# A change to a kernel

A Trainium2 kernel in raw Bass. Each change is traced through the code before it is run; then its result is given, and at the end why.

## The inputs

From the reference program:

~~~python
kernel_name = 'mk_macaron_d1_jaxref_r8_3e8491'
~~~

The reference program's inputs, by name, type and shape:

~~~text
L0_attn_x: float32 [8, 256, 256]
L0_attn_wq_idx: float32 [256, 2048]
L0_attn_wk_idx: float32 [256, 128]
L0_attn_w_iw: float32 [256, 16]
L0_attn_wq: float32 [256, 2048]
L0_attn_wk: float32 [256, 128]
L0_attn_wv: float32 [256, 128]
L0_attn_wo: float32 [2048, 256]
L0_ffn_gate_w: float32 [256, 8]
L0_ffn_w_gate: float32 [8, 256, 176]
L0_ffn_w_up: float32 [8, 256, 176]
L0_ffn_w_down: float32 [8, 176, 256]
L0_ffn_sw_gate: float32 [256, 352]
L0_ffn_sw_up: float32 [256, 352]
L0_ffn_sw_down: float32 [352, 256]
~~~

## The kernel

This version passes the check below. Parts that the changes do not touch are left out, as marked.

~~~python
import numpy as np
import concourse.bass as bass
import concourse.mybir as mybir
from collections import Counter
from contextlib import ExitStack
T = 2048
D = 256
DW = D + 2
NG = 4
GT = 512
NH = 16
NE = 8
HE = 176
NT = 39
NX = 7
BLOCK = 2432
PLACES = ([4608 + BLOCK * e for e in range(8)], [0, 2432, 4864, 8192, 10624, 13056, 16384, 18816])
ROOM = 2176
SPARE = NE * ROOM
CLEAR = 9
CLEARS = -(-(SPARE // 128 + 1) // CLEAR)
BATCHES = (((0, 1), (2, 3)), ((0, 1), (2,), (3,)))
NEG = -1e30
MARK = -3e38
SCALE = float(128) ** -0.5
EPS = 1e-5
TILES = [(b, h, 384 * b + 128 * h, 128 * (h + 1)) for b in range(2) for h in range(2)]
def order():
    def bring(*names):
        return [("bring", q) for q in names]
    def split(eh, el, *names):
        return [("split", q, eh, el) for q in names]
    def high(*names):
        return [("hi", q, "act") for q in names]
    def low(*names):
        return [("lo", q, "dve") for q in names]
    def lifts(*names):
        return [("lift", q) for q in names if q[3]]
    def centre(key, g, at, *engines):
        k = 4 // len(engines)
        return [("centre", key, g, at, eng, k * i, k) for i, eng in enumerate(engines)]
    def part(n, q):
        return ("ex", n, q // 2, q % 2)
    def scatters(n, *groups):
        return [st for r in range(2) for g in groups for st in
                [("tag", n, g)] * r + [("scatter", n, i, r) for i in range(4 * g, 4 * g + 4)]]
    def marks(n, *groups):
        return [("mark", n, g, 0) for g in groups]
    def spread(n, g, r):
        return [("scatter", n, i, r) for i in range(4 * g, 4 * g + 4)]
# ... lines 51 to 80 left out
    def prefetch(n):
        return [("fetch", n, j) for j in range(NX - 1)]
# ... lines 83 to 100 left out
    def fill1(s, late):
        if (s, late) == (1, 0):
            yield ("tables", 0)
        elif (s, late) == (2, 0):
            yield from [("zfill", 0), ("offs", 0, 7)]
        o, p, q = (0, 0, 2, 4, 6, 8, 11, 14, 16, 16)[s:s + 3]
        if late:
            yield from low(*parts[p:min(q, 9)]) + split("act", "dve", *parts[max(p, 9):max(q, 9)])
        else:
            yield from lifts(*parts[o:p])
        if (s, late) == (7, 1):
            yield from prefetch(0)
    yield from shared(0, [0, 2], fill1, 1)
    def fill2(j):
        names = [("sm", 1)] + [("wqi", k) for k in range(4)]
        if j >= 6 and j % 4 == 2:
            i = (j - 6) // 4
            if i and i <= len(names):
                yield from split("pool", "pool", names[i - 1])
            if i < len(names):
                yield from bring(names[i])
    yield from sparse(0, fill2)
    def weigh(name):
        return bring(name) + split("pool", "pool", name)
# ... lines 125 to 172 left out
    def begin_topk(g):
        left.extend((what, g, b, r) for b in range(2) for what, r in [("best", r) for r in range(4)] + [("mask", 0)])
        return [("causal", g, 0), ("causal", g, 1)]
    def drip(k):
        out = left[:k]
        del left[:k]
        return out
    nextq = [0]
    def ahead_to(U):
        while nextq[0] <= min(U, 63):
            yield ("q", nextq[0])
            nextq[0] += 1
# ... lines 185 to 347 left out
    def fill5(s, late):
        if late and s in (1, 2, 3):
            yield from sums[(0, 0, 1, 4, 6)[s]:(0, 1, 4, 6)[s]]
    yield from shared(1, [3], fill5)
    yield from sums[6:]
def buffer(key, g):
    return {"m0": (0, 1, 2, 3), "a": (1, 1, 1, 1), "q": (4, 4, 4, 4), "m1": (1, 5, 0, 6)}[key][g]
def slot(key, g):
    return {"m0": (0, 1, 2, 3), "a": (0, 1, 1, 1), "q": (0, 0, 0, 1), "m1": (4, 5, 0, 1)}[key][g]
def turned(which, g):
    return "q" if which and g in (1, 2) else "a"
def task(st):
    n, g, i = st[1:4]
    return 3 * ((0, 3, 1, 2), (0, 1, 2, 3))[n][g] + i
# ... lines 362 to 420 left out
    def __init__(self, e):
        self.e, self.had = e, {}
    def wait_ge(self, sem, value):
        if value > self.had.get(sem.name, 0):
            self.e.wait_ge(sem, value)
            self.had[sem.name] = value
def macaron_kernel(nc, x, cst_in, row_in, gw_in, wsh_in, wex_in, wqi_in, ws_in, wiw_in, wq_in, wo_in, out):
# ... lines 428 to 432 left out
    ALU = mybir.AluOpType
    ACT = mybir.ActivationFunctionType
    AX = mybir.AxisListType
# ... lines 436 to 438 left out
    with ctx:
        def sb(name, shape, dt=f32, stack=ctx):
            return stack.enter_context(nc.sbuf_tensor(name, shape, dt))
        def dram(name, shape, dt=f32):
            return nc.dram_tensor(name, shape, dt, kind="Internal").ap()
        def carve(arena, o, shape):
            v = arena[:, o:o + int(np.prod(shape))]
            if len(shape) == 2:
                v = v.rearrange("p (a b) -> p a b", b=shape[1])
            elif len(shape) == 3:
                v = v.rearrange("p (a b c) -> p a b c", b=shape[1], c=shape[2])
            return v
        def f(ap):
            return ap.bitcast(f32)
        X = sb("X", [128, 16, D])
        with ExitStack() as fs:
            XN23 = sb("XN23", [128, 2, 4, DW], f32, fs)
        with ExitStack() as fs:
            RAW = sb("RAW", [128, 31232], f32, fs)
        RT = sb("RT", [128, 7168], f32r)
        RR = sb("RR", [128, 24064], f32r)
        R1 = RR[:, 0:21504]
        RAWT, RAWR = RAW[:, 0:7168], RAW[:, 7168:31232]
        stage = sb("stage", [128, 2, 768])
# ... lines 463 to 468 left out
        SEL = sb("SEL", [128, 16, NE], bf16)
        TOT = sb("TOT", [128, 4, NE], bf16)
        XI = sb("XI", [128, 2, 16], u32)
        IDX = sb("IDX", [128, 8], u32)
# ... lines 473 to 475 left out
        PA = sb("PA", [128, 2816])
        ROW = sb("ROW", [128, 120])
        st6 = sb("st", [128, 16, 6])
        mv = sb("mv", [128, 16, 2])
        nt = sb("nt", [128, 16, 4])
        PS = [ctx.enter_context(nc.psum_tensor(f"ps{i}", [128, 512], f32)) for i in range(8)]
        XG = [dram(f"xg{n}", [SPARE + 128, DW]) for n in range(2)]
        YR = [dram(f"yr{n}", [2 * T + 128 * NT, D]) for n in range(2)]
        XN = carve(PA, 0, (4, DW))
        small = {}
        b = 4 * DW
        for name, shape in (("LG", (16, NE)), ("O1", (16, NE)), ("O2", (16, NE)), ("EX", (16, NE)), ("MS", (16, NE)),
                            ("T1", (16, NE)), ("T2", (16, NE)), ("m1", (16,)), ("m2", (16,)), ("k1", (16,)), ("m1x", (16,)),
                            ("ts8", (NE,)), ("NTI", (NE,)), ("NTF", (NE,)), ("BE", (NE,)), ("IB", (NE,)), ("DE", (NE,)),
                            ("ST2", (NE,)), ("OC", (2,)), ("MM", (NE, NE)), ("gw", (2, NE)), ("wiw", (2, NH)),
                            ("upper", (128,))):
            small[name] = carve(PA, b, shape)
            b += int(np.prod(shape))
        OFF, ROWS, CNTR = (PA[0:1, b + 40 * k:b + 40 * k + num].bitcast(i32) for k, num in enumerate((NT, NT, NE)))
        assert b + 88 <= 2816
        LG, O1, O2, EX, MS, T1, T2, m1, m2, k1, m1x, ts8, NTI, NTF, BE, IB, DE, ST2, OC, MM, gw, wiw, upper = small.values()
        less, first, wt = ROW[:, 0:64], ROW[:, 64:72], ROW[:, 72:80]
        steps, pcol, p128 = [ROW[:, 80:88], ROW[:, 88:96]], ROW[:, 96:97], ROW[:, 97:98]
        token = ROW[:, 98:114]
        class Work:
            def __init__(self, FA, RA):
                F = lambda o, *shape: carve(FA, o, shape)
                self.XF = F(1536, DW)
                self.YS = F(5 * DW, 4, D)
                self.back = F(0, 4, D)
                o = 5 * DW + 4 * D
                self.SM, self.TM = F(o, 2, GT), F(o + 1024, 2, GT)
                self.S, self.G = F(o, 2, 176), F(o + 352, 2, 256)
                self.XS = [F(DW * k + (o + 864 - 5 * DW if k > 4 else 0), DW) for k in range(NX)]
                self.GH, self.GL = carve(RA, 0, (3, GT)), carve(RA, 1536, (3, GT))
                self.XTH, self.XTL = carve(RA, 0, (3, D)), carve(RA, 768, (3, D))
                self.GTH, self.GTL = carve(RA, 1536, (2, D)), carve(RA, 2048, (2, D))
        with ExitStack() as fs:
            M0 = Work(sb("FA1", [128, 4362], f32, fs), sb("RA1", [128, 3072], f32r, fs))
        with ExitStack() as fs:
            A = lambda name, shape, dt=f32: sb(name, shape, dt, fs)
            SP = A("SP", [128, 2, 2, 384])
            W = [PA[:, 2048:2816], A("W", [128, 768])]
            PTH = R1[:, 16384:17152].rearrange("p (h n) -> p h n", h=2)
            PTL = R1[:, 17152:17920].rearrange("p (h n) -> p h n", h=2)
            OH, OL = R1[:, 17920:18432], R1[:, 18432:18944]
            QIH = R1[:, 18944:19200].rearrange("p (b n) -> p b n", b=2)
            QIL = R1[:, 19200:19456].rearrange("p (b n) -> p b n", b=2)
            QH = R1[:, 19456:20480].rearrange("p (r b n) -> p r b n", r=4, b=2)
            QL = R1[:, 20480:21504].rearrange("p (r b n) -> p r b n", r=4, b=2)
            QF = A("QF", [128, 4, 2, 128])
            KF = A("KF", [128, 2, 128])
            KH, KL = A("KH", [128, GT], f32r), A("KL", [128, GT], f32r)
            VH, VL = A("VH", [128, 4, 128], f32r), A("VL", [128, 4, 128], f32r)
            M8 = A("M8", [128, 4, 8])
            NB, SM, RC = (A(q, [128, 2, 4]) for q in ("NB", "SM", "RC"))
            R = A("R", [128, 2, 384])
            with ExitStack() as gs:
                KIH, KIL = sb("KIH", [128, GT], f32r, gs), sb("KIL", [128, GT], f32r, gs)
                IW = sb("IW", [128, 4, NH], f32, gs)
            with ExitStack() as gs:
                K2 = sb("K2", [128, 4, DW], f32, gs)
            I, IM = PA[:, 0:768], PA[:, 768:1536]
            KIF, QIF = carve(PA, 1536, (2, 128)), carve(PA, 1792, (2, 128))
        with ExitStack() as fs:
            FA = sb("FA", [128, 4362], f32, fs)
            M1 = Work(FA, sb("RA", [128, 3072], f32r, fs))
        MOE = [M0, M1]
        BLANK = [M0.XF[:, 0:DW], stage[:, 0, 0:DW]]
        IDLE = stage[:, 1, 0:256].bitcast(bf16)
        LT = [stage[0:2 * NE, 0, 0:GT], stage[0:2 * NE, 1, 256:256 + GT]]
        SHELF = [stage[:, 0, :], stage[:, 1, :]]
        NORMED = [XN, xn, XN23[:, 0], XN23[:, 1], carve(stage[:].rearrange("p a b -> p (a b)"), 0, (4, D)),
                  K2, carve(FA, 0, (4, DW))]
        BACK = [[M0.back, XN[:, :, 0:D]], [carve(RAWR, 1024 * k, (4, D)) for k in range(8)]]
        SLOTS = [(xh[:, k], xl[:, k]) for k in range(2)]
        SLOTS += [(carve(a_, o, (2, GT)), carve(a_, o + 1024, (2, GT)))
                  for a_, o in ((RT, 2064), (RT, 4112), (RT, 4608), (RR, 21504))]
        names = ["x0", "x1", "x2", "x3", "ident", "upper", "gw", "iwl", "row", "full0", "full1", *(f"raw{i}" for i in range(19)), "hi_act", "hi_pool", "lifted",
                 "lo_dve", "lo_pool", "ones", "upperb", "blank", "rstd", "xn_dve", "xn_act", "xt", "xh",
                 "ghi", "gates", "warm", "turnable", "gate", "selected", "cnt", "xi", "cntr", "offc", "offp", "off", "shifted", "expd", "raised", "idx",
                 "weights", "marked", *(f"sct{g}" for g in range(4)), "zf",
                 "gu", "gh",
                 "gl", "down", "xres", "tx", "xth", "hid", "sil", "tg", "gth", "sink", "kproj", "kf", "kh", "val",
                 "vr", "vh", "vl", "iwp", "qip", "qif", "qih", "lgp", "relu", "acc", "causal", "bias", "qp", "qf", "qh",
                 "sc", "exp", "rc", "scaled", "pt", "pth", "ov", "oh", "y", "dve", "pool",
                 *(f"bank{k}" for k in range(8)), *(f"xs{k}" for k in range(NX)), *(f"yst{k}" for k in range(4)),
                 *(f"back{k}" for k in range(8)), *(f"gain{g}" for g in range(4)), *(f"out{g}" for g in range(4))]
        S = {q: ctx.enter_context(nc.semaphore(f"s_{q}")) for q in names}
        block = ctx.enter_context(nc.Block())
        def weight(name):
            what, k = name[0], name[-1]
            if what == "sm":
                return ws_in[:, 256 * k:256 * k + 256], 256, (RR[:, 23552:24064] if k == 2 else
                                                              RT[:, 6144 + 512 * k:6656 + 512 * k])
            if what == "sh":
                return wsh_in[k], 768, (RR, RT)[name[1]][:, 1536 * k:1536 * k + 1536]
            if what == "ex":
                _, n, e, p = name
                w, o = (704, 0) if p == 0 else (512, 704)
                a = PLACES[n][e] + 2 * o
                return wex_in[e][:, o:o + w], w, RR[:, a:a + 2 * w]
            if what == "wqi":
                return wqi_in[k], 512, (RR[:, 15360 + 1024 * k:16384 + 1024 * k] if k > 5 else
                                        RT[:, 1024 * k:1024 * k + 1024])
            src, arena = {"wq": (wq_in, R1), "wo": (wo_in, R1[:, 8192:16384])}[what]
            return src[k], 512, arena[:, 1024 * k:1024 * k + 1024]
# ... lines 583 to 591 left out
        def hi_of(name):
            eng, value = upper_of[name]
            return S["hi_" + eng], value
        def lo_of(name):
            eng, value = stored[name]
            return S["lo_" + eng], value
        def span(m, q):
            return slice(4 * BATCHES[m][q][0], 4 * BATCHES[m][q][-1] + 4)
        def fetches(n, j):
            k = j % NX
            return n * len(range(k, NT, NX)) + j // NX + 1
        def stores(n, j):
            k = j % 4
            return n * len(range(k, NT, 4)) + j // 4 + 1
        def back(m, g, r):
            k = 2 * g + r
            return BACK[m][k], k, 1 + m if k < 2 else 1
        def own(name):
            return name[2] if name[0] == "sh" else 3 + 2 * name[2] + name[3]
        def room(name, w):
            if name[0] == "sh":
                o = 1536 * name[2] + 768
                return (RAWR, RAWT)[name[1]][:, o:o + 768]
            if name[0] == "ex":
                _, n, e, p = name
                o = PLACES[n][e] + (1408 if p else 0) + w
                return RAWR[:, o:o + w]
            return SHELF[landed[name][0]][:, 0:w]
        def arrived(name):
            if name[0] in ("sh", "ex"):
                return S[f"raw{own(name)}"], 16 * (name[1] + 1)
            return S[f"full{landed[name][0]}"], 16 * landed[name][1]
        GU = [st for st in stages if st[0] == "gu"]
        TURNS = {}
# ... lines 626 to 628 left out
        LOGITS = {st[1:3]: st for st in stages if st[0] == ("logits" if st[1:2] == (1,) else "unturn")}
        LAST = [[st for st in stages if st[0] == "count" and st[1] == m][-1] for m in range(2)]
        OFFS = [st for st in stages if st[0] == "offs"]
        PLACED = {(st[1], g): at[st].get("place", 0) + 1 for st in stages if st[0] == "place" for g in BATCHES[st[1]][st[2]]}
        CENTRED = {}
# ... lines 634 to 636 left out
        MARKED = {st[1:]: at[st].get("mark", 0) + 1 for st in stages if st[0] == "mark"}
        WEIGHED = {(st[1], g): at[st].get("choose", 0) + 1 for st in stages if st[0] == "choose"
                   for g in BATCHES[st[1]][st[2]]}
        def returned(m, g, r):
            return YR[m][T * r + 512 * g:T * r + 512 * g + 512, :].rearrange("(p t) d -> p t d", t=4)
        def drained(st, bank):
            return S[f"bank{bank}"], at[st].get(("bank", bank), 0) + 1
        def tm_done(c):
            if c < 0:
                return S["bank2"], 0
            return drained(GU[c], 2 + c % 2)
        def x_split(key, g):
            return [drained(*turn) for turn in TURNS[key, g]]
        def x_unread(key, g):
            if key == "m0":
                return S["gu"], 0
            if key == "a":
                return (S["gu"], (6, 24)[g]) if g < 2 else (S["qip"], 16 * g)
            if key == "q":
                return S["qp"], 16 * g
            return ((S["qip"], 64), (S["qip"], 64), (S["qp"], 48), (S["qp"], 64))[g]
        @block.tensor
        def _(e):
            t = Lane(e)
            regs = {}
            def three(o, pairs, first=True, last=True):
                seq = [q for lh, ll, rh, rl in pairs for q in ((lh, rh), (lh, rl), (ll, rh))]
                for i, (a, c) in enumerate(seq):
                    ins = e.matmul(o, a, c, start=first and i == 0, stop=last and i == len(seq) - 1,
                                   skip_group_check=True)
                return ins
            def plain(o, a, c, start=True, stop=True):
                return e.matmul(o, a, c, start=start, stop=stop, skip_group_check=True)
            def split_x(w, o, h, key, g):
                H, L = SLOTS[slot(key, g)]
                return [(w[:, o + 128 * dc:o + 128 * dc + 128], w[:, h + o + 128 * dc:h + o + 128 * dc + 128],
                         H[:, dc, :], L[:, dc, :]) for dc in range(2)]
            def narrow(bank, key, g, w, k):
                H, L = SLOTS[slot(key, g)]
                for i in range(4):
                    o, tok = 2 * k * i, slice(128 * i, 128 * i + 128)
                    for dc in range(2):
                        plain(PS[bank][:, o:o + 2 * k], H[:, dc, tok], w[:, dc, :], dc == 0, False)
                        ins = plain(PS[bank][:, o:o + k], L[:, dc, tok], w[:, dc, 0:k], False, dc == 1)
                return ins
            def products(bank, b, F, H, L, KXF, KXH, KXL):
                o, kb = PS[bank], slice(256 * b, 256 * b + 256)
                plain(o[:, 0:128], F[:, b, :], KXF[:, b, :])
                return three(o[:, 128:384], [(H[:, b, :], L[:, b, :], KXH[:, kb], KXL[:, kb])])
            for st in stages:
                kind, a, n = st[0], st[1:], at[st]
                def free(bank):
                    t.wait_ge(S[f"bank{bank}"], n.get(("bank", bank), 0))
                    t.wait_ge(S["xres"], n.get(("emptied", bank), 0))
# ... lines 691 to 706 left out
                elif kind == "logits" and a[0] == 0:
# ... lines 708 to 710 left out
                    H, L = SLOTS[slot("m0", g)]
# ... lines 712 to 731 left out
                elif kind == "count":
                    m, q, bank = a
                    groups = BATCHES[m][q]
                    o, num = 4 * groups[0], 4 * len(groups)
                    t.wait_ge(S["selected"], n.get("count", 0) + 1)
                    t.wait_ge(S["ones"], 1)
                    t.wait_ge(S["upperb"], 1)
# ... lines 739 to 743 left out
                    for i in range(num if q else 0):
                        plain(PS[bank][:, 8 * i:8 * i + 8], onesb[:], TOT[:, q, :], False, False)
                    plain(PS[bank][:, 8 * num:8 * num + 8], onesb[:], TOT[:, q + 1, :], True, True).then_inc(S["cnt"], 1)
                elif kind == "offs":
                    m, bank = a
                    t.wait_ge(S["offc"], m + 1)
                    free(bank)
                    plain(PS[bank][0:1, 0:NT], OC[0:NT, 0:1], ident[0:NT, 0:NT])
                    plain(PS[bank][0:1, 64:64 + NT], OC[0:NT, 1:2], ident[0:NT, 0:NT]).then_inc(S["offp"], 1)
                elif kind == "gu":
                    m, g, i = a
# ... lines 755 to 763 left out
                elif kind == "down":
# ... lines 765 to 767 left out
                    GH, GL = MOE[m].GH, MOE[m].GL
# ... lines 769 to 778 left out
                elif kind == "turn_x":
                    m, j = a
                    t.wait_ge(S[f"xs{j % NX}"], 16 * fetches(m, j))
                    bank = j % 2
                    free(bank)
# ... lines 784 to 787 left out
                elif kind == "hidden":
# ... lines 789 to 799 left out
                    for dc in range(2):
                        H, L = (v[:, j % 3, 128 * dc:128 * dc + 128] for v in (MOE[m].XTH, MOE[m].XTL))
# ... lines 802 to 814 left out
                elif kind == "sink":
# ... lines 816 to 819 left out
                    H, L = MOE[m].GTH[:, j % 2, :], MOE[m].GTL[:, j % 2, :]
# ... lines 821 to 825 left out
                elif kind == "project":
# ... lines 827 to 832 left out
                    H, L = SLOTS[slot(key, g)]
# ... lines 834 to 854 left out
                elif kind == "iw":
# ... lines 856 to 859 left out
                    free(1)
                    narrow(1, "a", g, wiws, NH).then_inc(S["iwp"], 1)
                elif kind in ("qi", "q"):
                    g, h = a if kind == "qi" else divmod(a[0], 16)
# ... lines 864 to 871 left out
                elif kind == "l":
# ... lines 873 to 878 left out
                    F, H, L = (QF[:, h % 4], QH[:, h % 4], QL[:, h % 4]) if g < 2 else (QIF, QIH, QIL)
# ... lines 880 to 882 left out
                elif kind == "scores":
                    U = a[0]
# ... lines 885 to 894 left out
                elif kind == "flip_p":
                    U = a[0]
# ... lines 897 to 904 left out
                elif kind == "pv":
                    U = a[0]
# ... lines 907 to 917 left out
                elif kind == "wo":
                    U = a[0]
# ... lines 920 to 939 left out
        def _(e):
            t = Lane(e)
            def copy(o, i):
                return e.activation(o, i, ACT.Copy)
            for st in stages:
# ... lines 945 to 956 left out
                elif kind == "gates":
                    t.wait_ge(S["gw"], 16)
                    copy(gws[:, :, 0:NE], gw).then_inc(S["ghi"], 1)
                    t.wait_ge(S["iwl"], 16)
                    copy(wiws[:, :, 0:NH], wiw).then_inc(S["ghi"], 1)
                elif kind == "centre" and a[3] == "act":
                    key, g, o, _, from_, num = a
                    t.wait_ge(S["rstd"], n["moments"])
                    t.wait_ge(S["xt"], n.get(("flipped", buffer(key, g)), 0))
                    if key == "a":
                        t.wait_ge(S["sct1"], 128)
# ... lines 968 to 991 left out
                elif kind == "shift":
                    r = span(*a)
                    t.wait_ge(S["shifted"], n.get("shift", 0) + 1)
                    e.activation(EX[:, r, :], EX[:, r, :], ACT.Exp).then_inc(S["expd"], 1)
                    e.activation(m2[:, r], m2[:, r], ACT.Exp).then_inc(S["raised"], 1)
                elif kind == "tm":
                    m, g, i = a
# ... lines 999 to 1002 left out
                    t.wait_ge(S["idx"], n.get("turn_x", 0))
                    e.activation(MOE[m].SM[:, s % 2, :], PS[s % 2][:, :], ACT.Silu).then_inc(S[f"bank{s % 2}"], 1)
                elif kind == "gh":
                    m, g, i = a
                    s, c = task(st), n.get("gh", 0)
                    t.wait_ge(*tm_done(c))
                    t.wait_ge(S["down"], c - 2)
                    copy(MOE[m].GH[:, s % 3, :], MOE[m].TM[:, s % 2, :]).then_inc(S["gh"], 1)
                elif kind == "turn_x":
                    m, j = a
# ... lines 1013 to 1015 left out
                    if j == 0:
                        t.wait_ge(S["down"], n["down"])
                    copy(MOE[m].XTH[:, j % 3, :], PS[j % 2][:, 0:256]).then_inc(S["xth"], 1)
                elif kind == "hidden":
                    m, j = a
# ... lines 1021 to 1023 left out
                    if j == 0:
                        t.wait_ge(*tm_done(n["tm"] - 1))
                    e.activation(MOE[m].S[:, j % 2, :], PS[2 + j % 2][:, 0:176], ACT.Silu).then_inc(S["sil"], 1)
                elif kind == "turn_g":
                    m, j = a
                    c = NT * m + j
                    t.wait_ge(S["tg"], c + 1)
                    t.wait_ge(S["sink"], c - 1)
                    copy(MOE[m].GTH[:, j % 2, :], PS[4 + j % 2][:, 0:256]).then_inc(S["gth"], 1)
                elif kind == "sink" and a[1] % 2 == 0:
                    m, j = a
                    t.wait_ge(S["sink"], NT * m + j + 1)
                    t.wait_ge(S[f"yst{j % 4}"], 16 * (stores(m, j) - 1))
                    copy(MOE[m].YS[:, j % 4, :], PS[6][:, 0:256]).then_inc(S["bank6"], 1)
                elif kind == "attention":
                    t.wait_ge(S["down"], n["down"])
# ... lines 1040 to 1045 left out
                elif kind == "project":
                    which, g = a
                    c = n.get("project", 0)
                    XF, XH = ((KIF, KIH), (KF, KH))[which]
# ... lines 1050 to 1063 left out
                elif kind in ("qi", "q"):
                    if kind == "qi":
# ... lines 1066 to 1068 left out
                        if g < 2:
                            F, H = QF[:, h % 4], QH[:, h % 4]
                            t.wait_ge(S["lgp"], 2 * (c - 3))
                        else:
                            F, H = QIF, QIH
                            t.wait_ge(S["lgp"], 2 * c)
                    else:
                        c = a[0]
                        h = c % 16
                        F, H = QF[:, h % 4], QH[:, h % 4]
# ... lines 1079 to 1084 left out
                elif kind == "l":
                    c = n.get("l", 0)
                    for b in range(2):
                        t.wait_ge(S["lgp"], 2 * c + b + 1)
                        t.wait_ge(S["acc"], 4 * c - 2 + 2 * b)
                        if b == 0:
                            t.wait_ge(S["vl"], 2 * n.get("values", 0))
                        e.activation(R[:, b, :], PS[1 + b][:, 0:384], ACT.Relu).then_inc(S[f"bank{1 + b}"], 1)
                elif kind == "scores":
                    U = a[0]
# ... lines 1095 to 1103 left out
                elif kind == "flip_p":
                    U = a[0]
# ... lines 1106 to 1109 left out
                elif kind == "pv":
                    U = a[0]
# ... lines 1112 to 1115 left out
        def _(e):
# ... lines 1117 to 1119 left out
            def then(ins):
                own[0] += 1
                ins.then_inc(S["dve"], 1)
                return own[0]
            def after(value):
                t.wait_ge(S["dve"], value)
            def tt(o, p, q, alu):
                return e.tensor_tensor(o, p, q, alu)
            def ts(o, i, p, q, o1, o2=ALU.bypass):
                return e.tensor_scalar(o, i, p, q, o1, o2) if q is not None else e.tensor_scalar(o, i, p, None, o1)
            for st in stages:
                kind, a, n = st[0], st[1:], at[st]
                def x_ready(key, g):
                    if key == "m0":
                        t.wait_ge(S[f"x{g}"], 16)
                    elif key == "a" and g:
                        t.wait_ge(S[f"gain{g}"], 32)
                    else:
                        t.wait_ge(S["xres"], whole[0 if key == "a" else "a", g])
                if kind == "blank" and a[0] == 0:
                    then(e.memset(TOT[:, 0, :], 0.0))
                    e.memset(onesb[:], 1.0).then_inc(S["ones"], 1)
                    t.wait_ge(S["upper"], 16)
                    e.tensor_copy(upperb[:], upper).then_inc(S["upperb"], 1)
                if kind == "blank":
                    m = a[0]
# ... lines 1146 to 1148 left out
                    t.wait_ge(S["row"], 16)
                    ts(BLANK[m][:, D + 1:D + 2], pcol, float(4 * T + 128 * NT), None, ALU.add).then_inc(S["blank"], 1)
                elif kind == "gates":
                    t.wait_ge(S["ghi"], 1)
                    tt(gws[:, :, NE:2 * NE], gw, f(gws[:, :, 0:NE]), ALU.subtract).then_inc(S["gates"], 1)
                    t.wait_ge(S["ghi"], 2)
                    tt(wiws[:, :, NH:2 * NH], wiw, f(wiws[:, :, 0:NH]), ALU.subtract).then_inc(S["gates"], 1)
                elif kind == "stats":
                    key, first_, num, o = a
# ... lines 1158 to 1189 left out
                elif kind == "centre" and a[3] == "dve":
                    key, g, o, _, from_, num = a
                    t.wait_ge(S["rstd"], n["moments"])
                    t.wait_ge(S["xt"], n.get(("flipped", buffer(key, g)), 0))
                    if key == "a":
                        t.wait_ge(S["sct1"], 128)
# ... lines 1196 to 1206 left out
                elif kind in ("flip", "half"):
                    key, g = a[0:2]
                    H, L = SLOTS[slot(key, g)]
# ... lines 1210 to 1212 left out
                elif kind == "unturn" or kind == "logits" and a[0] == 1:
# ... lines 1214 to 1222 left out
                    after(c)
                    tt(LG[:, 4 * g:4 * g + 4, :], LG[:, 4 * g:4 * g + 4, :], two[:, :, 1, :], ALU.add).then_inc(
                        S[f"bank{bank}"], 1)
                elif kind in ("pick", "sel"):
# ... lines 1227 to 1237 left out
                    for src, top, one in ((LG, m1, O1),) if kind == "pick" else ((MS, m2, O2),):
# ... lines 1239 to 1245 left out
                        after(c)
                        c = then(tt(one[:, r, :], T1[:, r, :], across(k1), ALU.is_equal))
                        after(c)
                        if one is O1:
                            c = then(e.scalar_tensor_tensor(MS[:, r, :], O1[:, r, :], MARK, LG[:, r, :],
                                                            ALU.mult, ALU.add))
                            after(c)
                    if kind == "pick":
                        continue
                    c = then(tt(SEL[:, r, :], O1[:, r, :], O2[:, r, :], ALU.add))
                    after(c)
                    c = then(e.tensor_reduce(ts8, SEL[:, r, :].rearrange("p t e -> p e t"), AX.X, ALU.add))
                    after(c)
                    tt(TOT[:, q + 1, :], TOT[:, q, :], ts8, ALU.add).then_inc(S["selected"], 1)
                elif kind == "place":
                    m, q, bank = a
                    groups = BATCHES[m][q]
                    o, num = 4 * groups[0], 4 * len(groups)
                    r = slice(o, o + num)
                    last = q + 1 == len(BATCHES[m])
                    starts = first.rearrange("p (o e) -> p o e", o=1).to_broadcast([128, num, NE])
                    ps = PS[bank]
                    t.wait_ge(S["cnt"], n.get("place", 0) + 1)
# ... lines 1269 to 1290 left out
                    after(c2)
                    e.tensor_copy(XI[:, 1, r], k1[:, r]).then_inc(S["xi"], 1)
                elif kind == "tables":
                    m = a[0]
# ... lines 1295 to 1315 left out
                    after(c)
                    e.tensor_scalar(OC[:, 1:2], k1[:, 0:1], p128, float(SPARE), ALU.add, ALU.min).then_inc(
                        S["offc"], 1)
                elif kind == "offs":
                    m, bank = a
                    t.wait_ge(S["offp"], m + 1)
                    if m:
                        t.wait_ge(S["hid"], NT)
                        t.wait_ge(S[f"xs{38 % NX}"], 16 * fetches(0, 38))
                    ts(OFF, PS[bank][0:1, 0:NT], float(PLACES[m][0]), None, ALU.add).then_inc(S["off"], 1)
                    e.tensor_copy(ROWS, PS[bank][0:1, 64:64 + NT]).then_inc(S[f"bank{bank}"], 1)
                elif kind == "shift":
# ... lines 1328 to 1332 left out
                    after(c)
                    tt(EX[:, r, :], LG[:, r, :], across(m1), ALU.subtract).then_inc(S["shifted"], 1)
                elif kind == "choose":
                    m = a[0]
# ... lines 1337 to 1346 left out
                    after(c)
                    c = then(ts(W2[:, 0, r], k1[:, r], 0.5, None, ALU.mult))
                    after(c)
                    t.wait_ge(S["raised"], n.get("choose", 0) + 1)
                    tt(W2[:, 1, r], W2[:, 0, r], m2[:, r], ALU.mult).then_inc(S["weights"], 1)
                elif kind == "mark":
                    m, g, r = a
                    rows = NORMED[buffer(f"m{m}", g)]
                    t.wait_ge(S["weights"], WEIGHED[m, g])
                    if r:
                        t.wait_ge(S[f"sct{g}"], 128 * m + 64)
                    c = then(e.tensor_copy(rows[:, :, D], W2[:, r, 4 * g:4 * g + 4]))
                    after(c)
                    ts(rows[:, :, D + 1], token[:, 4 * g:4 * g + 4], float(T * r), None, ALU.add).then_inc(S["marked"], 1)
                elif kind == "tm":
                    m, g, i = a
                    s, c = task(st), n.get("tm", 0)
                    bank = 2 + s % 2
                    t.wait_ge(*drained(GU[c], s % 2))
                    t.wait_ge(S["gu"], 2 * c + 2)
                    t.wait_ge(S["gl"], c - 1)
                    tt(MOE[m].TM[:, s % 2, :], MOE[m].SM[:, s % 2, :], PS[bank][:, :], ALU.mult).then_inc(
                        S[f"bank{bank}"], 1)
                elif kind == "gl":
# ... lines 1371 to 1391 left out
                elif kind == "hidden":
# ... lines 1393 to 1397 left out
                    if j == 0:
                        t.wait_ge(*tm_done(n["tm"] - 1))
                    t.wait_ge(S[f"xs{j % NX}"], 16 * fetches(m, j))
                    w = MOE[m].XS[j % NX][:, D:D + 1]
                    both = lambda v: v.rearrange("p (o c) -> p o c", o=1).to_broadcast([128, 2, 64])
# ... lines 1403 to 1413 left out
                elif kind == "sink" and a[1] % 2 == 1:
                    m, j = a
                    t.wait_ge(S["sink"], NT * m + j + 1)
                    t.wait_ge(S[f"yst{j % 4}"], 16 * (stores(m, j) - 1))
                    e.tensor_copy(MOE[m].YS[:, j % 4, :], PS[7][:, 0:256]).then_inc(S["bank7"], 1)
                elif kind == "sum":
                    m, g, r = a[0:3]
# ... lines 1421 to 1423 left out
                    t.wait_ge(S[f"back{k}"], 16 * fill)
                    t.wait_ge(S["xres"], max(wrote.get(4 * g + i, 0) for i in rows))
                    tt(xs, xs, src[:, rows[0]:rows[-1] + 1, :], ALU.add).then_inc(S["xres"], 1)
                    for i in rows:
                        wrote[4 * g + i] = n["xres"] + 1
# ... lines 1429 to 1436 left out
                elif kind == "project":
                    which, g = a
                    c = n.get("project", 0)
                    XH, XL = ((KIH, KIL), (KH, KL))[which]
# ... lines 1441 to 1455 left out
                elif kind == "iw":
# ... lines 1457 to 1460 left out
                    after(c)
                    tt(IW[:], IW[:], two[:, :, 1, :], ALU.add).then_inc(S["bank1"], 1)
                elif kind in ("qi", "q"):
                    if kind == "qi":
                        g, h = a
                        H, L = (QH[:, h % 4], QL[:, h % 4]) if g < 2 else (QIH, QIL)
                        t.wait_ge(S["qih"], 16 * g + h + 1)
                    else:
                        H, L = QH[:, a[0] % 4], QL[:, a[0] % 4]
# ... lines 1470 to 1516 left out
                elif kind == "scores":
                    U = a[0]
# ... lines 1519 to 1532 left out
                elif kind == "scale":
                    U = a[0]
# ... lines 1535 to 1538 left out
                elif kind == "flip_p":
                    U = a[0]
# ... lines 1541 to 1544 left out
                elif kind == "pv":
                    U = a[0]
                    t.wait_ge(S["oh"], U + 1)
                    tt(OL, PS[5][:, :], f(OH), ALU.subtract).then_inc(S["bank5"], 1)
                elif kind == "wo" and a[0] % 16 >= 14:
                    U = a[0]
# ... lines 1551 to 1557 left out
        def _(e):
            t = Lane(e)
            own = [0]
            def then(ins):
                own[0] += 1
                ins.then_inc(S["pool"], 1)
                t.wait_ge(S["pool"], own[0])
            for st in stages:
                kind, a, n = st[0], st[1:], at[st]
                if kind == "warm" and not n.get("warm", 0):
                    e.memset(stage[:, 1, 0:256], 1.0).then_inc(S["warm"], 1)
                elif kind == "split":
                    name, eh, el = a
                    _, w, dst = weight(name)
                    if eh == "pool":
                        t.wait_ge(*arrived(name))
                        if name[0] in ("sm", "wqi"):
                            t.wait_ge(S["gu"], 18 if name in (("sm", 0), ("wqi", 4), ("wqi", 5)) else 12)
                            t.wait_ge(S["sink"], NT if name in (("wqi", 6), ("wqi", 7), ("sm", 2)) else 0)
                            for g in range(4):
                                t.wait_ge(S[f"sct{g}"], 128)
# ... lines 1579 to 1591 left out
                elif kind == "scatter":
# ... lines 1593 to 1599 left out
                    t.wait_ge(S["marked"], MARKED.get((m, g, r), 0))
                    e.indirect_dma_start(
                        out=XG[m], out_offset=bass.IndirectOffsetOnAxis(ap=XI[:, r, i:i + 1], axis=0),
                        in_=NORMED[buffer(f"m{m}", g)][:, i % 4, :], in_offset=None).then_inc(S[f"sct{g}"], 16)
                elif kind == "turn_x":
                    m, j = a
                    t.wait_ge(S[f"xs{j % NX}"], 16 * fetches(m, j))
                    if j >= 8:
                        t.wait_ge(S[f"yst{j % 4}"], 16 * stores(m, j - 8))
                    e.tensor_scalar(IDX[:, j % 8:j % 8 + 1], pcol, float(2 * T + 128 * j), MOE[m].XS[j % NX][:, D + 1:DW],
                                    ALU.add, ALU.min).then_inc(S["idx"], 1)
                elif kind == "sink":
                    m, j = a
                    t.wait_ge(S["idx"], NT * m + j + 1)
                    t.wait_ge(*drained(st, 6 + j % 2))
                    e.indirect_dma_start(
                        out=YR[m], out_offset=bass.IndirectOffsetOnAxis(ap=IDX[:, j % 8:j % 8 + 1], axis=0),
                        in_=MOE[m].YS[:, j % 4, :], in_offset=None).then_inc(S[f"yst{j % 4}"], 16)
                elif kind == "gain":
                    m, g, r = a
# ... lines 1620 to 1639 left out
                elif kind == "scale":
                    U = a[0]
# ... lines 1642 to 1650 left out
        def _(e):
# ... lines 1652 to 1661 left out
            for st in stages:
# ... lines 1663 to 1677 left out
                elif kind == "clear":
                    t.wait_ge(S["blank"], 2)
                    k, num = a[0], min(CLEAR, SPARE // 128 + 1 - CLEAR * a[0])
                    rows = XG[1][128 * CLEAR * k:128 * (CLEAR * k + num), :].rearrange("(k p) d -> p k d", p=128)
                    e.dma_start(rows, BLANK[1].rearrange("p (o d) -> p o d", o=1).to_broadcast([128, num, DW])).then_inc(
                        S["zf"], 16)
                elif kind == "zfill":
# ... lines 1685 to 1692 left out
                elif kind == "fetch":
# ... lines 1694 to 1698 left out
                    if j >= NX:
                        t.wait_ge(S["tx"], NT * m + j - NX + 1)
                        t.wait_ge(S["idx"], NT * m + j - NX + 1)
                        t.wait_ge(*drained(("hidden", m, j - NX), 2 + (j - NX) % 2))
                    elif j > 4:
                        t.wait_ge(S["gl"], n["gl"])
                    row = e.value_load(ROWS[0:1, j:j + 1], min_val=0, max_val=SPARE)
                    e.dma_start(MOE[m].XS[j % NX], XG[m][bass.ds(row, 128), :]).then_inc(S[f"xs{j % NX}"], 16)
                elif kind == "read":
                    m, g, r = a
# ... lines 1709 to 1723 left out
def kernel(**inputs):
# ... lines 1725 to 1729 left out
    def halves(w):
        return w.reshape(2, 128, w.shape[1]).transpose(1, 0, 2)
    def shared(w):
        w = _np.concatenate([w, _np.zeros((D, 32), w.dtype)], axis=1)
        return halves(w).reshape(128, 2, 3, 128).transpose(2, 0, 1, 3).reshape(3, 128, 256)
    down = _np.concatenate([a["ffn_sw_down"], _np.zeros((32, D), a["ffn_sw_down"].dtype)], axis=0).reshape(3, 128, D)
    wsh = _np.concatenate([shared(a["ffn_sw_gate"]), shared(a["ffn_sw_up"]), down], axis=2)
    def by_pairs(w):
        return halves(w).reshape(128, 2, 8, 2, 128).transpose(2, 0, 3, 1, 4).reshape(8, 128, 512)
# ... lines 1739 to 1765 left out
    for name in arrays:
        arrays[name] = _np.ascontiguousarray(arrays[name])
        args.append(nc.dram_tensor(name, arrays[name].shape, _mybir.dt.from_np(arrays[name].dtype),
                                   kind="ExternalInput").ap())
    args.append(nc.dram_tensor("out_0", (T, D), _mybir.dt.float32, kind="ExternalOutput").ap())
# ... lines 1771 to 1774 left out
~~~

## The check

Each version is built for the chip and then run in the instruction-level simulator with its race detector on. The run must end, and the outputs must be finite and agree with the reference within bounds. A version can fail by a data race, a semaphore race, a deadlock, NaN or inf, wrong values, a read of memory that it has not written, or a refusal by the build. The simulator fills memory that was never written with NaN and refuses most reads of bytes that still belong to an earlier tile.

## Change 1, to the kernel above

~~~diff
--- before.py
+++ after.py
@@ -5,7 +5,7 @@
 from contextlib import ExitStack
 T = 2048
 D = 256
-DW = D + 2
+DW = 272
 NG = 4
 GT = 512
 NH = 16
@@ -486,14 +486,14 @@
         b = 4 * DW
         for name, shape in (("LG", (16, NE)), ("O1", (16, NE)), ("O2", (16, NE)), ("EX", (16, NE)), ("MS", (16, NE)),
                             ("T1", (16, NE)), ("T2", (16, NE)), ("m1", (16,)), ("m2", (16,)), ("k1", (16,)), ("m1x", (16,)),
-                            ("ts8", (NE,)), ("NTI", (NE,)), ("NTF", (NE,)), ("BE", (NE,)), ("IB", (NE,)), ("DE", (NE,)),
+                            ("NTI", (NE,)), ("NTF", (NE,)), ("BE", (NE,)), ("IB", (NE,)), ("DE", (NE,)),
                             ("ST2", (NE,)), ("OC", (2,)), ("MM", (NE, NE)), ("gw", (2, NE)), ("wiw", (2, NH)),
                             ("upper", (128,))):
             small[name] = carve(PA, b, shape)
             b += int(np.prod(shape))
         OFF, ROWS, CNTR = (PA[0:1, b + 40 * k:b + 40 * k + num].bitcast(i32) for k, num in enumerate((NT, NT, NE)))
         assert b + 88 <= 2816
-        LG, O1, O2, EX, MS, T1, T2, m1, m2, k1, m1x, ts8, NTI, NTF, BE, IB, DE, ST2, OC, MM, gw, wiw, upper = small.values()
+        LG, O1, O2, EX, MS, T1, T2, m1, m2, k1, m1x, NTI, NTF, BE, IB, DE, ST2, OC, MM, gw, wiw, upper = small.values()
         less, first, wt = ROW[:, 0:64], ROW[:, 64:72], ROW[:, 72:80]
         steps, pcol, p128 = [ROW[:, 80:88], ROW[:, 88:96]], ROW[:, 96:97], ROW[:, 97:98]
         token = ROW[:, 98:114]
@@ -511,7 +511,7 @@
                 self.XTH, self.XTL = carve(RA, 0, (3, D)), carve(RA, 768, (3, D))
                 self.GTH, self.GTL = carve(RA, 1536, (2, D)), carve(RA, 2048, (2, D))
         with ExitStack() as fs:
-            M0 = Work(sb("FA1", [128, 4362], f32, fs), sb("RA1", [128, 3072], f32r, fs))
+            M0 = Work(sb("FA1", [128, 5 * DW + 3072], f32, fs), sb("RA1", [128, 3072], f32r, fs))
         with ExitStack() as fs:
             A = lambda name, shape, dt=f32: sb(name, shape, dt, fs)
             SP = A("SP", [128, 2, 2, 384])
@@ -527,18 +527,18 @@
             KF = A("KF", [128, 2, 128])
             KH, KL = A("KH", [128, GT], f32r), A("KL", [128, GT], f32r)
             VH, VL = A("VH", [128, 4, 128], f32r), A("VL", [128, 4, 128], f32r)
-            M8 = A("M8", [128, 4, 8])
+            M8 = carve(stage[:, 1, :], 576, (4, 8))
             NB, SM, RC = (A(q, [128, 2, 4]) for q in ("NB", "SM", "RC"))
             R = A("R", [128, 2, 384])
             with ExitStack() as gs:
                 KIH, KIL = sb("KIH", [128, GT], f32r, gs), sb("KIL", [128, GT], f32r, gs)
-                IW = sb("IW", [128, 4, NH], f32, gs)
+                IW = carve(stage[:, 1, :], 512, (4, NH))
             with ExitStack() as gs:
                 K2 = sb("K2", [128, 4, DW], f32, gs)
             I, IM = PA[:, 0:768], PA[:, 768:1536]
             KIF, QIF = carve(PA, 1536, (2, 128)), carve(PA, 1792, (2, 128))
         with ExitStack() as fs:
-            FA = sb("FA", [128, 4362], f32, fs)
+            FA = sb("FA", [128, 5 * DW + 3072], f32, fs)
             M1 = Work(FA, sb("RA", [128, 3072], f32r, fs))
         MOE = [M0, M1]
         BLANK = [M0.XF[:, 0:DW], stage[:, 0, 0:DW]]
@@ -550,7 +550,7 @@
         BACK = [[M0.back, XN[:, :, 0:D]], [carve(RAWR, 1024 * k, (4, D)) for k in range(8)]]
         SLOTS = [(xh[:, k], xl[:, k]) for k in range(2)]
         SLOTS += [(carve(a_, o, (2, GT)), carve(a_, o + 1024, (2, GT)))
-                  for a_, o in ((RT, 2064), (RT, 4112), (RT, 4608), (RR, 21504))]
+                  for a_, o in ((RT, 8 * DW), (RT, 8 * DW + 2048), (RT, 4608), (RR, 21504))]
         names = ["x0", "x1", "x2", "x3", "ident", "upper", "gw", "iwl", "row", "full0", "full1", *(f"raw{i}" for i in range(19)), "hi_act", "hi_pool", "lifted",
                  "lo_dve", "lo_pool", "ones", "upperb", "blank", "rstd", "xn_dve", "xn_act", "xt", "xh",
                  "ghi", "gates", "warm", "turnable", "gate", "selected", "cnt", "xi", "cntr", "offc", "offp", "off", "shifted", "expd", "raised", "idx",
@@ -1254,9 +1254,9 @@
                         continue
                     c = then(tt(SEL[:, r, :], O1[:, r, :], O2[:, r, :], ALU.add))
                     after(c)
-                    c = then(e.tensor_reduce(ts8, SEL[:, r, :].rearrange("p t e -> p e t"), AX.X, ALU.add))
+                    c = then(e.tensor_reduce(T1[:, o, :], SEL[:, r, :].rearrange("p t e -> p e t"), AX.X, ALU.add))
                     after(c)
-                    tt(TOT[:, q + 1, :], TOT[:, q, :], ts8, ALU.add).then_inc(S["selected"], 1)
+                    tt(TOT[:, q + 1, :], TOT[:, q, :], T1[:, o, :], ALU.add).then_inc(S["selected"], 1)
                 elif kind == "place":
                     m, q, bank = a
                     groups = BATCHES[m][q]
@@ -1606,7 +1606,7 @@
                     t.wait_ge(S[f"xs{j % NX}"], 16 * fetches(m, j))
                     if j >= 8:
                         t.wait_ge(S[f"yst{j % 4}"], 16 * stores(m, j - 8))
-                    e.tensor_scalar(IDX[:, j % 8:j % 8 + 1], pcol, float(2 * T + 128 * j), MOE[m].XS[j % NX][:, D + 1:DW],
+                    e.tensor_scalar(IDX[:, j % 8:j % 8 + 1], pcol, float(2 * T + 128 * j), MOE[m].XS[j % NX][:, D + 1:D + 2],
                                     ALU.add, ALU.min).then_inc(S["idx"], 1)
                 elif kind == "sink":
                     m, j = a
~~~

### Trace

1. The hunks, in order.
- `DW` goes from 258 to 272. It sizes `XN23`, `XG`, `XN`, `K2`, `XF`, `XS`, `BLANK`, `NORMED[6]`, and sets `b = 4 * DW`, the `YS` offset and `o` in `Work`.
- `ts8` leaves the `PA` list and the unpacking.
- `FA1` becomes `5 * DW + 3072`.
- `M8` becomes `stage[:, 1, 576:608]`, and `IW` becomes `stage[:, 1, 512:576]`.
- `FA` becomes `5 * DW + 3072`.
- `SLOTS[2]` and `SLOTS[3]` move to `RT` offsets `8 * DW` and `8 * DW + 2048`.
- The `sel` reduce writes `T1[:, o, :]` and the `TOT` add reads it.
- The `turn_x` operand becomes `D + 1:D + 2`.

2. `Work` layout. Old: `5 * 258 + 3072 = 4362`, which matches the old constant. New: 4432.
- `o = 1360 + 1024 = 2384`, and `TM` ends at `2384 + 2048 = 4432`.
- `XS[0..4]` cover 0 to 1360, and `YS` covers 1360 to 2384.
- `G` ends at `o + 864 = 3248`. `XS[5]` covers 3248 to 3520 and `XS[6]` 3520 to 3792.
- `XF` covers 1536 to 1808, inside `YS` as 1536 to 1794 was before. `NORMED[6]` ends at 1088.

Everything is in bounds. `XS[5]` still straddles `SM` and `TM` (3408), and its fetch keeps `t.wait_ge(S["gl"], n["gl"])` for `j > 4`.

3. `PA` layout. The old small arrays total 896 + 64 + 56 + 2 + 64 + 16 + 32 + 128 = 1258, so `b` ended at 1032 + 1258 = 2290. New: 1088 + 1250 = 2338, and `2338 + 88 = 2426 <= 2816` holds.

`gw` moves from 2114 to 2162, `wiw` to 2178, and `upper` to 2210 to 2338. All stay inside `W[0] = PA[:, 2048:2816]`. `m1` moves from 1928 to 1984, `k1` is at 2016, `m1x` ends at 2048, and `NTI` now starts at 2048 where it started at 2000. `NTI` to `OC` therefore move from under `QIF` to under `W[0]`. Both of those are attention buffers, and the stage order that separates them from the routing stages is left out.

4. `RT` slots. `RT` lies over `XN23` and `RAW`, since those stacks close before it is allocated. `XN23` spans `8 * DW` words: old 2064, which matches the old constant, new 2176. `SLOTS[2]` is 2176 to 4224 and `SLOTS[3]` is 4224 to 6272, within 7168.

Does the new end collide with something? `weight(("sm", 0))` returns `RT[:, 6144:6656]`. The old slot 3 ended at 6160, an overlap of 16 words; the new overlap is 128. Slot 3 serves only `("m0", 3)`. The Pool split waits `S["gu"]` for 18 when the name is `("sm", 0)`. `x_unread` gives 6 increments per group, and `task` places group 3 second, so its reads end at 12. The wait for 18 covers the wider overlap for a Pool split. The ScalarE split lines are left out.

5. `T1[:, o, :]`. The lines that bind `o` in `sel` are left out. If `o` is the batch start as in `place`, it takes 0, 8 and 12, giving a `[128, 8]` fp32 SBUF row, legal for `tensor_reduce`. The last reader of `T1` is the `is_equal`, followed by `after(c)`. The reduce is followed by `after(c)` before the add. The add signals only `selected`, not `dve`; the next writer of that row lies in the left-out lines.

6. `turn_x` operand. `D + 1:D + 2` is column 257, the same column `D + 1:DW` named before. The width stays 1.

7. SBUF space. Growth per partition is 280 B for `FA1` or `FA` and 224 B for `K2`. `M8` releases 128 B and `IW` 256 B. The growth of `xn` depends on lines 463 to 468, which are left out, so the total cannot be formed. Growth is under 1 KiB.

8. `IW` and `M8` in `stage[:, 1, 512:608]`. Other names on these bytes:
- `SHELF[1]`, columns `0:w`. It takes `sm` with w = 256, which stops short, and `wqi`, `wq`, `wo` with w = 512, which end exactly at 512.
- `NORMED[4]`, flat 0 to 1024, which is `stage[:, 1, 0:256]` at most.
- `IDLE`, 0 to 256.
- `BLANK[1] = stage[:, 0, 0:272]`, on the other half.
- `LT[1] = stage[0:16, 1, 256:768]`, which overlaps on partitions 0 to 15. It belongs to `logits` of pass 0 and `unturn`, before attention. The waits between those reads and the first `iw` write are in left-out lines.

A race here is possible but is not shown by the printed code.

9. Columns 258 to 271 of the scattered rows. The scatter reads the full row: `in_=NORMED[buffer(f"m{m}", g)][:, i % 4, :]`, now 272 wide. Who writes those rows? `mark` writes `rows[:, :, D]` and `rows[:, :, D + 1]`. The `tag` stage is left out. The `centre` bodies are left out, but their source `X` is `D` wide. At 258 these writers covered the whole row. At 272, 14 columns remain, and no hunk adds a writer for them.

First trips, m = 0, g = 0, i = 0: the source is `XN[:, 0, :] = PA[:, 0:272]`, and words 258 to 271 are read. Which earlier writers touch `PA` there? The small arrays start at 1088. `I = PA[:, 0:768]` is written in attention, which comes after the scatters: `centre` for key `"a"` waits `S["sct1"]` for 128. `BACK[0][1] = XN[:, :, 0:D]` stops at column 256. Those words have no writer before the scatter.

For g = 2 and 3 the sources are `XN23[:, 0]` and `XN23[:, 1]`, which share bytes with `RAW` and `RT`. The pad words there were never written under the name `XN23`, and may hold bytes of `RAW` or `RT`. For m = 1, `K2` lies over `KIH` and `KIL`, and `NORMED[6]` lies over earlier tensors, with the same gap.

10. What follows from the pad. `BLANK[m]` is `DW` wide, and its fill in lines 1146 to 1148 is left out; the `clear` DMA reads all 272 columns. The scatter copies the pad into `XG[m]`, and `fetch` brings it into `XS`. Consumers read columns 0 to 255, `D:D + 1` and `D + 1:D + 2` only. NaN fill in the pad therefore never enters arithmetic and never reaches the output. The fault is the read itself. The check lists a read of memory that was not written as a failure, and the simulator refuses bytes that belong to an earlier tile. A run that tolerated the never-written pad of `XN` would still meet the aliased `K2` rows for m = 1.

11. Weighing. The build looks sound: the assert holds, every carve is in bounds, and growth is small. The read of unwritten pad columns by the first `scatter` stages occurs on every schedule, in the first routing pass. It comes before `IW` and `M8` are touched, and before the moved `PA` arrays meet `W[0]`. The possible races of steps 3 and 8 come later and rest on unseen waits. A pass would need the simulator to let a DMA carry unwritten and aliased bytes without objection. The forecast is a refused read of unwritten or stale memory at the indirect scatter.

Verdict before the run: it reads memory that it has not written, or goes out of bounds (chance of passing: 22 in 100).

### Result

The version read memory that it had not written, or went out of bounds.

~~~text
RuntimeError: Attempt to read data for sbuf tensor PA (id: 25) accessed memory that's partially uninitialized
~~~

## Trying a fix

Step 9 found this fault. The uninitialized part of `PA` is the pad of `XN`: columns 258 to 271 of each row, first `PA[:, 258:272]`, read by `scatter`. `DW = 272` set it off. The pad needs a writer ordered before `marked`; `mark` serves every scattered buffer.

~~~diff
--- before.py
+++ after.py
@@ -1148,4 +1148,5 @@
                     after(then(e.memset(BLANK[m], 0.0)))
                     t.wait_ge(S["row"], 16)
+                    after(then(e.memset(BLANK[m][:, D + 2:DW], 0.0)))
                     ts(BLANK[m][:, D + 1:D + 2], pcol, float(4 * T + 128 * NT), None, ALU.add).then_inc(S["blank"], 1)
                 elif kind == "gates":
@@ -1356,4 +1357,6 @@
                     if r:
                         t.wait_ge(S[f"sct{g}"], 128 * m + 64)
+                    else:
+                        then(e.memset(rows[:, :, D + 2:DW], 0.0))
                     c = then(e.tensor_copy(rows[:, :, D], W2[:, r, 4 * g:4 * g + 4]))
                     after(c)
~~~

The existing `after(c)` waits for the memset too, so `marked` publishes a written pad to each scatter. The `BLANK` memset covers its pad whatever the left-out fill writes. `then` counts both new increments, and no space is added. The remaining risks are that aliases of the pad have waits that miss it, and that the moved `IW`, `M8`, `NTI` or `T1` use exposes a later race. The odds lean towards a pass. Chance of passing: 66 in 100.

The patched version passed the check.

The run bears out that the pad of `XN` had to be written before the scatters. The message names only `PA`, and the pads of the other scattered buffers were not tested one by one. The version was not run on a chip. The patch cures the fault by a real write and keeps every hunk of the change. The context of the patch prints the fill that the trace could not see, `after(then(e.memset(BLANK[m], 0.0)))`. It covers all of `BLANK[m]`, the pad included, so the added `BLANK` memset and its wait are more than needed; the memset in `mark` is the cure.

## Why change 1 failed

The rule comes from the message: a DMA's read of partly unwritten bytes is refused, whether or not arithmetic uses them. At `DW = D + 2` no pad existed, so the writers of columns 0 to 257 covered the whole row.

On a chip the DMAs would likely carry stale bytes through `XG` into `XS`, whose printed readers stop before the pad, so likely only the checker objects (not run).

The trace in hindsight. The forecast was right. Step 9 decided it.

Step 3 is false in "`NTI` to `OC` therefore move from under `QIF`": `OC` already started at 2048, under `W[0]`; only `NTI` to `ST2` (2000 to 2048) move.

Step 4 is false in "places group 3 second, so its reads end at 12": `(0, 3, 1, 2)[3]` is 2, so group 3 runs third and ends at 18, exactly the wait.

Steps 5, 7, 8, 9 and 10 rested partly on left-out lines. The message settles step 11's doubt: the read is refused. The patched version keeps the overlaps of steps 3 and 8, and the simulator flagged none. Its context shows that the fill left open in step 10 already covers the whole of `BLANK[m]`.

To carry over. When a row width is padded, list every DMA or other instruction that reads the whole row (`[:, i % 4, :]`) and find a writer for the new columns in each source buffer before its first read, even if no arithmetic uses them.
